# A change to a kernel

A Trainium2 kernel in raw Bass. Each change is traced through the code before it is run; then its result is given, and at the end why.

## The inputs

The reference program's inputs, by name, type and shape:

~~~text
x: float32 [8, 100, 256]
ctx_1024: float32 [8, 361, 256]
mask_Bx1x1xS2_bf1: bool [8, 1, 1, 361]
g_xattn: float32 [2]
g_ffn: float32 [2]
L0_xattn_Wq: float32 [256, 1024]
L0_xattn_Wkv: float32 [256, 2048]
L0_xattn_Wout: float32 [1024, 256]
L0_xattn_bout: float32 [256]
L0_ffn_w_ln1: float32 [256]
L0_ffn_Wq: float32 [256, 1024]
L0_ffn_Wkva: float32 [256, 64]
L0_ffn_Wkvb: float32 [32, 512]
L0_ffn_Wo: float32 [1024, 256]
L0_ffn_w_ln2: float32 [256]
L0_ffn_Wgate: float32 [256, 8]
L0_ffn_expert_bias: float32 [8]
L0_ffn_Wg: float32 [8, 256, 128]
L0_ffn_Wu: float32 [8, 256, 128]
L0_ffn_Wd: float32 [8, 128, 256]
L0_ffn_sWg: float32 [1, 256, 128]
L0_ffn_sWu: float32 [1, 256, 128]
L0_ffn_sWd: float32 [1, 128, 256]
L1_xattn_w_q: float32 [256, 256]
L1_xattn_b_q: float32 [256]
L1_xattn_w_k: float32 [256, 256]
L1_xattn_b_k: float32 [256]
L1_xattn_w_v: float32 [256, 256]
L1_xattn_b_v: float32 [256]
L1_xattn_w_o: float32 [256, 256]
L1_xattn_b_o: float32 [256]
L1_ffn_centroid: float32 [8, 256]
L1_ffn_Wg: float32 [8, 256, 684]
L1_ffn_bg: float32 [8, 684]
L1_ffn_W1: float32 [8, 256, 684]
L1_ffn_b1: float32 [8, 684]
L1_ffn_W2: float32 [8, 684, 256]
L1_ffn_b2: float32 [8, 256]
~~~

## The kernel

This version passes the check below. Parts that the changes do not touch are left out, as marked.

~~~python
from contextlib import ExitStack
import numpy as np
import concourse.bass as bass
from concourse import mybir
F32 = mybir.dt.float32
BF16 = mybir.dt.bfloat16
F32R = mybir.dt.float32r
U8 = mybir.dt.uint8
U32 = mybir.dt.uint32
ALU = mybir.AluOpType
ACT = mybir.ActivationFunctionType
AX_X = mybir.AxisListType.X
B, S, D = 8, 100, 256
KV = 361
KVE = KV + KV % 2
T = B * S
P = 128
KD = D // P
# ... lines 19 to 26 left out
E1, HID1 = 8, 684
GU1 = 4 * HID1
DN1 = 6 * D
HH = HID1 // 2
# ... lines 31 to 43 left out
def program(nc, t):
    with ExitStack() as ctx:
# ... lines 46 to 49 left out
        def part(name, shape, region, at, dt=F32R):
            return nc.alloc_sbuf_tensor_at(name, shape, dt, offset=base[region] + 4 * at)
        X = sb("X", [P, KD, T])
        Y = sb("Y", [P, KD, T])
        XC = sb("XC", [P, KD, T])
        SQ = sb("SQ", [P, KD, T])
        STD = sb("STD", [P, 2, HALF])
        CTX = sb("CTX", [P, 3, KD, KVE])
        RQ = sb("RQ", [P, 6400])
        RO = sb("RO", [P, 6400])
# ... lines 60 to 62 left out
        IDN = sb("IDN", [P, P])
# ... lines 64 to 69 left out
        COLS = sb("COLS", [P, 28])
        G4 = sb("G4", [P, 4])
        TG = sb("TG", [P, 4])
        GB = sb("GB", [P, 4])
        SM0 = sb("SM0", [P, 3, S])
        RT = sb("RT", [S, 14, B * 8])
        RTC = sb("RTC", [S, 8, B])
# ... lines 77 to 79 left out
        CENTS = sb("CENTS", [P, 64])
        M32 = sb("M32", [S, 2, 2, 32], F32R)
        MK8 = sb("MK8", [P, 91])
        MKF = sb("MKF", [P, KV])
        MKR = sb("MKR", [P, KVE], F32R)
        PS = ctx.enter_context(nc.psum_tensor("PS", [P, 8, 512], F32))
        def cut(region, at, n, parts=P):
            return region[0:parts, at:at + n]
# ... lines 88 to 90 left out
        VSB = cut(RW, 9392, 1200).rearrange("p (s c) -> p s c", s=3)
# ... lines 92 to 131 left out
        XL = part("XL", [P, KD, T], "RO", KD * T)
        HTH = part("HTH", [P, 3, HALF], "RO", 2 * KD * T)
        HTL = part("HTL", [P, 3, HALF], "RO", 2 * KD * T + 3 * HALF)
        WTS = part("WTS", [40, T], "SQ", 0)
# ... lines 136 to 142 stand in the diff
        VPF = cut(RQ, 3200, 3072, CH).rearrange("p (s c x) -> p s c x", s=2, c=3)
# ... lines 144 to 151 left out
        OT1 = part("OT1", [P, 2, T], "XC", 0, F32)
        PTC = WK[:, :, :].rearrange("p s c -> p (s c)")[0:CH].rearrange("p (s c q) -> p s c q", s=2, c=3)
        OPPOSITE, SUMS, UN = STD[:, 0, 0:2 * S], STD[:, 0, 2 * S:4 * S], STD[:, 1, 0:2 * S]
# ... lines 155 to 158 left out
        CENT2 = CENTS[:, 16:32].rearrange("p (k c) -> p k c", k=KD)
        CENTSQ = CENTS[:, 32:48].rearrange("p (k c) -> p k c", k=KD)
        CSQ = CENTS[0:S, 48:56]
        ASIDE = MKF[:, 0:16]
        PARTS6 = RT[:, 12, 0:6 * B].rearrange("p (b c) -> p b c", b=B)
        MOMENTS = RT[:, 13, 0:2 * B].rearrange("p (b c) -> p b c", b=B)
        SHIFTS, NORMSQ, RSTD = RT[:, 13, 2 * B:3 * B], RT[:, 13, 3 * B:4 * B], RTC[:, 7, :]
        RAW = [cut(RB, 0, GU1), cut(RB, 3840, GU1), cut(RQ, 0, GU1)]
        GUH = [part("GUH0", [P, 4, 2, HH], "RW", 0), part("GUH1", [P, 4, 2, HH], "RW", GU1)]
        GUL = [part("GUL0", [P, 4, 2, HH], "RW", 2 * GU1), part("GUL1", [P, 4, 2, HH], "RW", 3 * GU1)]
# ... lines 169 to 176 stand in the diff
        XB = part("XB", [P, 6, D], "Y", 0, F32)
        YO = part("YO", [P, 2, D], "RQ", GU1 + B * D, F32)
        XTH = part("XTH", [P, 2, KD, P], "SQ", 0)
        XTL = part("XTL", [P, 2, KD, P], "SQ", 2 * KD * P)
# ... lines 181 to 206 left out
        XROWS = nc.dram_tensor("token_rows", (T, D), F32, kind="Internal").ap()
# ... lines 208 to 212 left out
        FAR = RT[:, 9, 0:2 * B]
# ... lines 214 to 219 left out
        names = """x_loaded0 x_loaded1 averages_loaded constants_loaded vectors_loaded a_wq_loaded a_wkv_loaded
# ... lines 221 to 240 left out
            expert_weights_high_ready expert_weights_low_ready c_query_summed c_query_copied
# ... lines 242 to 249 stand in the diff
            weights_loaded2 down_loaded0 down_loaded1 hidden_turned rows_out_ready
            rows_added bias_rows_ready slot_rows_ready first_rows_set moe_turned
            moe_turned_copied router_result_ready""".split()
        sem = {n: ctx.enter_context(nc.semaphore(n)) for n in names}
        def half(n):
            return slice(n * HALF, (n + 1) * HALF)
        def tok(b):
            return slice(b * S, (b + 1) * S)
# ... lines 258 to 281 left out
            return w[:, :, i * (TI0 // 2) * P:(i + 1) * (TI0 // 2) * P]
# ... lines 283 to 288 stand in the diff
            def load(dst, src, name):
                sp.dma_start(dst, src).then_inc(sem[name], 16)
            load(AVG[:, :], t["avg"], "averages_loaded")
# ... lines 292 to 319 left out
            sp.wait_ge(sem["a_output_summed"], 4)
            sp.wait_ge(sem["a_heads_mixed"], TI0 * B)
# ... lines 322 to 328 stand in the diff
                if b >= 4:
                    sp.wait_ge(sem["c_values_summed"], 2 * (b - 3))
                slot = 3 if b % 4 == 3 else (B + b % 4) % 3
                load(context_c(b)[:, :, 0:KV], t["ctxT"][:, b, :, :], f"context_loaded{slot}")
            def store_keys(b):
                s = b % 2
                sp.wait_ge(sem["c_keys_low_ready"], 2 * b + 2)
                sp.dma_start(KSC[s].rearrange("(k p) n c -> p k n c", p=P),
                             KTHL[:, s, :, :, :].bitcast(F32)).then_inc(sem[f"c_keys_stored{s}"], 16)
            def load_keys(b):
# ... lines 339 to 342 left out
                    sp.wait_ge(sem["c_query_turned_up"], 16)
# ... lines 344 to 346 left out
                rows = 5 if b < 3 else 1
                sp.wait_ge(sem["mask_stored"], 16)
# ... lines 349 to 352 left out
            sp.wait_ge(sem["mask_ready"], 2)
            sp.dma_start(MSC, MKR[:, :].bitcast(F32)).then_inc(sem["mask_stored"], 16)
# ... lines 355 to 381 left out
            sp.wait_ge(sem["c_turned_scores_summed"], 12 * (B - 1))
            load_weights(1)
            load_weights(2)
            sp.wait_ge(sem["c_turned_scores_summed"], 12 * B)
            sp.wait_ge(sem["moe1_small_loaded"], 48)
# ... lines 387 to 399 stand in the diff
                if k + 4 < NBLK:
                    sp.wait_ge(sem["expert_weights_low_ready"], N0 + 2 * (k + 1) + 2)
                    load_weights(k + 4)
# ... lines 403 to 409 stand in the diff
            def mm(out, lhsT, rhs, start, stop):
                return pe.matmul(out, lhsT, rhs, start=start, stop=stop)
# ... lines 412 to 680 left out
            def project(b, part_):
# ... lines 682 to 689 left out
                        pe.wait_ge(sem["c_values_copied"], 2 * (b - 2))
# ... lines 691 to 700 left out
                else:
# ... lines 702 to 709 stand in the diff
                           k == 0, k == 1)
                if c:
                    m.then_inc(sem["c_values_summed"], 1)
            pe.wait_ge(sem["b_added_to_y"], 4)
            mixture(0, TILES0)
            pe.wait_ge(sem["c_weights_loaded"], 32)
# ... lines 716 to 718 left out
            for i in range(4):
                n, mo = divmod(i, 2)
                pe.wait_ge(sem["norm_done"], 8 + n + 1)
                pe.wait_ge(sem["moe_added_to_x"], 4)
                pe.wait_ge(sem["c_operands_ready"], 2)
# ... lines 724 to 726 left out
            def stack_queries(n):
                pe.wait_ge(sem["zeros_set"], 5)
                for pair in range(8):
                    i = 8 * n + pair
                    m_, at = divmod(pair, 4)
# ... lines 732 to 734 left out
                        pe.wait_ge(sem[("c_query_stacked_even", "c_query_stacked_odd")[(i - 3) % 2]], (i - 3) // 2 + 1)
# ... lines 736 to 738 left out
                       True).then_inc(sem["c_query_turned_up"], 1)
# ... lines 740 to 742 left out
            def scores(q, j):
# ... lines 744 to 747 left out
                    pe.wait_ge(sem["c_query_slots_ready"], 3 + 2 * b + 1)
                    pe.wait_ge(sem["c_query_low_ready"], 5)
                if i >= 2:
                    pe.wait_ge(sem["c_maximum_found"], i - 1)
                pair = 2 * g + j // 2
# ... lines 753 to 759 left out
                    pe.wait_ge(sem["c_query_stacked_even"], 8)
# ... lines 761 to 764 left out
            def turned_scores(q, c):
# ... lines 766 to 771 left out
                for x in range(2):
                    pair = 2 * g + x
# ... lines 774 to 776 left out
            def mix_v(q):
                b, g = divmod(q, 4)
                pe.wait_ge(sem["c_exp_taken"], 3 * q + 3)
# ... lines 780 to 792 stand in the diff
                        m = mm(PS[32 * j:32 * j + 32, 6, g * S:(g + 1) * S],
                               VPF[0:CHS[c], b % 2, c, at:at + 32],
                               PTC[0:CHS[c], q % 2, c, j * S:(j + 1) * S], c == 0, c == 2)
                m.then_inc(sem["c_heads_mixed"], 1)
            def fold_output():
                pe.wait_ge(sem["c_aside_ready"], 2)
                pe.wait_ge(sem["c_operands_ready"], 3)
                for k in range(KD):
# ... lines 801 to 807 stand in the diff
            def fold_centroids():
                pe.wait_ge(sem["router_operand_ready"], 2)
# ... lines 810 to 849 stand in the diff
                    scores(q + 2, 0)
                if 0 <= q < QUADS:
# ... lines 852 to 879 left out
                if q == -1:
# ... lines 881 to 895 stand in the diff
            for b in range(1, B):
# ... lines 897 to 913 left out
            def up1(k, j):
                pe.wait_ge(sem["expert_weights_low_ready"], N0 + 2 * k + j + 1)
                pe.wait_ge(sem["x_low_ready"], 2 + k + 1)
# ... lines 917 to 923 stand in the diff
                hi, lo = GUH[k % 2], GUL[k % 2]
                for c, name in enumerate(("gate_summed", "up_summed")):
                    out = PS[:, 2 * j + c, 0:HH]
                    at = c * HID1 + j * HH
# ... lines 928 to 941 left out
            def down1(k):
# ... lines 943 to 948 left out
                for x in range(6):
                    rows = HT1 if x else HT1 + 1
# ... lines 951 to 967 left out
        def _(act):
            def norm(i):
# ... lines 970 to 980 left out
                for n in range(2):
# ... lines 982 to 984 left out
                    act.activation(STD[:, n, :], PS[:, 4 + n, 0:HALF], ACT.Ln,
                                   bias=COLS[:, 15:16]).then_inc(sem["norm_log_taken"], 1)
                    act.wait_ge(sem["norm_log_taken"], 2 * i + n + 1)
                    act.activation(STD[:, n, :], STD[:, n, :], ACT.Exp, scale=-0.5).then_inc(sem["norm_rstd_ready"], 1)
            def add_bias(name, first, col, gate, done, slots):
                for i in range(4):
                    n, mo = divmod(i, 2)
# ... lines 992 to 1023 left out
                act.wait_ge(sem["zeros_set"], 1)
# ... lines 1025 to 1137 left out
                    act.wait_ge(sem["router_scores_shifted"], 2)
                    act.activation(RT[:, 0, :], RT[:, 0, :], ACT.Sqrt).then_inc(sem["router_function_taken"], 1)
                act.wait_ge(sem["router_scores_shifted"], (1, 3)[which])
                dst = RT[:, 0, :] if which == 0 else RTC[:, 2, :]
                act.activation(dst, dst, ACT.Exp).then_inc(sem["router_function_taken"], 1)
# ... lines 1143 to 1165 left out
            def copies(b, piece):
                if piece < 2:
# ... lines 1168 to 1170 left out
                    act.activation(KTHL[:, b % 2, piece, 0, 0:KV], PS[:, key_bank(b, piece), 0:KV], ACT.Identity,
                                       bias=COLS[:, 8 + piece:9 + piece]).then_inc(sem["c_keys_copied"], 1)
                    return
                if b >= 2:
                    act.wait_ge(sem["c_heads_mixed"], 4 * (b - 1))
                act.wait_ge(sem["zeros_set"], 6)
                act.wait_ge(sem["c_values_summed"], 2 * b + piece - 1)
# ... lines 1178 to 1183 left out
                act.copy(dst, src).then_inc(sem["c_values_copied"], 1)
# ... lines 1185 to 1189 left out
            def exp_c(q, c):
                act.wait_ge(sem["c_turned_scores_summed"], 3 * q + c + 1)
                if q >= 2:
                    act.wait_ge(sem["c_heads_mixed"], q - 1)
                act.activation(PTC[0:CHT[c], q % 2, c, :], PS[0:CHT[c], 2 + c, 0:4 * S],
                               ACT.Exp).then_inc(sem["c_exp_taken"], 1)
            def place_maxima(q):
# ... lines 1197 to 1199 left out
                for u in range(2):
# ... lines 1201 to 1207 stand in the diff
            for i in range(4):
                n, mo = divmod(i, 2)
                act.wait_ge(sem["c_query_summed"], i + 1)
                act.wait_ge(sem["c_operands_ready"], 2)
                act.activation(QCH[:, mo, half(n)], PS[:, i, 0:HALF], ACT.Identity,
                               bias=COLS[:, 6 + mo:7 + mo]).then_inc(sem["c_query_copied"], 1)
            def stack_even(n):
                for pair in range(0, 8, 2):
                    i = 8 * n + pair
                    act.wait_ge(sem["c_query_turned_up"], i + 1)
                    act.copy(QALL[0:96, pair, half(n)],
                             PS[0:96, 4 + i % 3, 0:HALF]).then_inc(sem["c_query_stacked_even"], 1)
            def weights_there(k):
                act.wait_ge(sem[f"weights_loaded{k % 3}"], 16 * (k // 3 + 1))
            def gu_high(k, j):
                weights_there(k)
                if k >= 2:
                    act.wait_ge(sem["up_summed"], N0 + 2 * (k - 2) + 2)
                act.copy(GUH[k % 2][:, :, j, :], raw_gu(k, j)).then_inc(sem["expert_weights_high_ready"], 1)
            stack_even(0)
            copies(1, 0)
# ... lines 1229 to 1243 stand in the diff
                    copies(b, 3)
# ... lines 1245 to 1258 left out
                if q == 14:
                    act.wait_ge(sem["moe1_small_loaded"], 16)
                    act.activation(CENTSQ, CENT, ACT.Square).then_inc(sem["c_aside_ready"], 1)
# ... lines 1262 to 1277 stand in the diff
                if k:
# ... lines 1279 to 1286 left out
            def hidden_high(k, j):
                act.wait_ge(sem["hidden_turned"], 2 * k + j + 1)
                if k:
                    act.wait_ge(sem["down_summed"], N0 + k)
# ... lines 1291 to 1306 stand in the diff
            for k in range(NBLK + 1):
# ... lines 1308 to 1322 left out
        def _(pool):
            pool.memset(VSB, 0.0).then_inc(sem["zeros_set"], 1)
# ... lines 1325 to 1357 left out
                                   ALU.mult).then_inc(sem["c_query_slots_ready"], 1)
# ... lines 1359 to 1361 left out
            pool.wait_ge(sem["c_query_slots_ready"], 2)
            pool.wait_ge(sem["c_weights_loaded"], 32)
            wq = W1A[:, 0, :, :]
            pool.tensor_scalar(wq, wq, 0.25, None, ALU.mult).then_inc(sem["c_operands_ready"], 1)
# ... lines 1366 to 1373 stand in the diff
            eye = IDN[:, :].rearrange("p (j x) -> p j x", j=4)
            pool.tensor_tensor(PICK[:, :, :, :].rearrange("p h j x -> p (h j) x"),
                               ONES[:, 0:96].unsqueeze(1).to_broadcast([P, 8, 96]),
                               COLS[:, 27:28].unsqueeze(2).to_broadcast([P, 8, 96]),
                               ALU.mult).then_inc(sem["zeros_set"], 1)
            pool.wait_ge(sem["zeros_set"], 2)
            for h, r in ((0, 0), (1, 1), (0, 2)):
                pool.tensor_copy(sel(h, r), eye).then_inc(sem["zeros_set"], 1)
            pool.wait_ge(sem["zeros_set"], 5)
            set_slots(2)
            pool.wait_ge(sem["c_query_slots_ready"], 3)
            pool.memset(VP, 1.0).then_inc(sem["zeros_set"], 1)
            def mask_queries(b):
                pool.wait_ge(sem["c_query_stacked_even"], 4 * (b // HB + 1))
# ... lines 1388 to 1393 left out
                                       ALU.mult).then_inc(sem["c_query_slots_ready"], 1)
            pool.wait_ge(sem["zeros_set"], 6)
# ... lines 1396 to 1399 left out
            pool.wait_ge(sem["router_operand_ready"], 2)
            pool.wait_ge(sem["gated_biases_ready"], 4)
            pool.tensor_tensor(ASIDE[:, 8:10], ASIDE[:, 8:10], GB[:, 2:4], ALU.add).then_inc(sem["c_operands_ready"], 1)
            pool.wait_ge(sem["c_operands_ready"], 4)
# ... lines 1404 to 1409 stand in the diff
            pool.wait_ge(sem["zeros_set"], 7)
            pool.memset(HTT1[96:P, 0, :], 1.0).then_inc(sem["zeros_set"], 1)
# ... lines 1412 to 1425 left out
            pool.wait_ge(sem["rows_stored"], 16)
            pool.wait_ge(sem["router_result_ready"], 5)
            gather_rows(0)
# ... lines 1429 to 1435 stand in the diff
                if k:
                    add_rows(k - 1)
        @block.vector
        def _(dve):
            chain = [0]
            def link(ins):
                chain[0] += 1
                ins.then_inc(sem["dve_step_done"], 1)
                dve.wait_ge(sem["dve_step_done"], chain[0])
            def norm(i):
# ... lines 1446 to 1453 left out
                for n in range(2):
# ... lines 1455 to 1460 left out
                    else:
                        for k in range(KD):
                            ins = dve.scalar_tensor_tensor(XC[:, k, half(n)], src[:, k, half(n)],
# ... lines 1464 to 1476 left out
            dve.wait_ge(sem["zeros_set"], 1)
            zeros = VSB[:, 0, 0:3 * KD].rearrange("p (s k c) -> p s k c", s=3, k=KD)
# ... lines 1479 to 1552 left out
                        dve.wait_ge(sem["zeros_set"], 1)
# ... lines 1554 to 1654 left out
                                      ALU.subtract).then_inc(sem["router_scores_shifted"], 1)
                    dve.wait_ge(sem["router_function_taken"], 1)
# ... lines 1657 to 1659 left out
                                      ALU.max).then_inc(sem["router_scores_shifted"], 1)
                    dve.wait_ge(sem["router_function_taken"], 2)
# ... lines 1662 to 1678 left out
                                      ALU.subtract).then_inc(sem["router_scores_shifted"], 1)
                    dve.wait_ge(sem["router_function_taken"], 3)
# ... lines 1681 to 1686 left out
                dve.tensor_copy(RTH[:, :], RT[:, 13, :]).then_inc(sem["router_operand_ready"], 1)
                dve.wait_ge(sem["router_operand_ready"], which + 1)
# ... lines 1689 to 1698 left out
            def mixture(which, tiles):
# ... lines 1700 to 1750 left out
                                          ALU.mult, ALU.add).then_inc(sem["mask_ready"], 1)
                    if which == 0 and i == 12:
                        dve.tensor_scalar(MKR[:, 0:KV], MKF[:, :], COLS[:, 23:24], COLS[:, 24:25],
                                          ALU.mult, ALU.add).then_inc(sem["mask_ready"], 1)
# ... lines 1755 to 1761 left out
                for i in range(4):
                    n, mo = divmod(i, 2)
# ... lines 1764 to 1789 left out
            for i in range(4):
                n, mo = divmod(i, 2)
                dve.wait_ge(sem["c_query_summed"], i + 1)
                dve.wait_ge(sem["c_operands_ready"], 2)
# ... lines 1794 to 1800 left out
                    dve.wait_ge(sem["c_query_turned_up"], i + 1)
# ... lines 1802 to 1804 left out
            dve.wait_ge(sem["c_query_stacked_even"], 4)
# ... lines 1806 to 1810 left out
            def top(q, j):
# ... lines 1812 to 1815 left out
                dve.tensor_reduce(SM1[:, q % 2, j:j + 1], PS[0:S, i % 2, 0:KVE], AX_X, ALU.max,
                                  negate=True).then_inc(sem["c_maximum_found"], 1)
            def split_maxima(q):
                top_ = SM1[:, q % 2, :].rearrange("p (x u) -> p x u", x=2)
                dve.wait_ge(sem["c_maximum_found"], 4 * q + 4)
# ... lines 1821 to 1823 left out
                link(dve.tensor_copy(M32[:, q % 2, :, 1:3], top_))
# ... lines 1825 to 1867 stand in the diff
                dve.tensor_tensor(GUL[k % 2][:, :, j, :], raw_gu(k, j), GUH[k % 2][:, :, j, :],
                                  ALU.subtract).then_inc(sem["expert_weights_low_ready"], 1)
            for q in range(-2, QUADS):
                b, g = divmod(q, 4)
                ahead = q + 2 < QUADS
# ... lines 1873 to 1885 stand in the diff
                    top(q + 2, 2)
# ... lines 1887 to 1890 left out
                if q == 26:
                    dve.wait_ge(sem["moe1_small_loaded"], 48)
                    dve.tensor_copy(PICKB[:, 0:E1], PICKED).then_inc(sem["router_result_ready"], 1)
                    dve.wait_ge(sem["c_turned_scores_summed"], 12 * 6)
# ... lines 1895 to 1914 stand in the diff
                    return RT[:, i, :].rearrange("p (b e) -> p b e", b=B)
                def wide(a):
                    return a.unsqueeze(2).to_broadcast([S, B, 8])
                each = lambda a, n: a.unsqueeze(2).to_broadcast([P, E1, n])
                dve.wait_ge(sem["norm_rstd_ready"], 11)
                dve.wait_ge(sem["c_statistics_found"], B)
                link(dve.scalar_tensor_tensor(NORMSQ, MOMENTS[:, :, 1], float(D), RSTD, ALU.mult, ALU.mult))
# ... lines 1922 to 1927 stand in the diff
                link(dve.tensor_scalar(RT[:, 0, :], RT[:, 0, :], 1e-12, None, ALU.max))
                for c in range(2):
                    src, top, one = (v(0), v(3))[c], RTC[:, 3 + c, :], v(1 + c)
                    ins = dve.tensor_reduce(top, src, AX_X, ALU.max)
                    if c:
                        ins.then_inc(sem["router_scores_shifted"], 1)
                        dve.wait_ge(sem["router_scores_shifted"], 2)
# ... lines 1935 to 1937 left out
                    link(dve.tensor_tensor(v(5), v(5), RANK[:, :].unsqueeze(1).to_broadcast([S, B, 8]), ALU.mult))
                    link(dve.tensor_reduce(RTC[:, 5, :], v(5), AX_X, ALU.max))
                    link(dve.tensor_tensor(one, v(5), wide(RTC[:, 5, :]), ALU.is_equal))
# ... lines 1941 to 1949 stand in the diff
                link(dve.tensor_reduce(FULL, STEP, AX_X, ALU.add))
                link(dve.tensor_tensor(FRONT, BEFORE, FULL.unsqueeze(1).to_broadcast([P, E1, E1]), ALU.mult))
# ... lines 1952 to 1961 left out
                link(dve.tensor_tensor(mine, both, v(3).unsqueeze(1).to_broadcast([S, 2, B, E1]), ALU.mult))
                link(dve.tensor_reduce(SLOTS, mine, AX_X, ALU.add))
# ... lines 1964 to 1969 stand in the diff
                                  HOME.rearrange("p (c b) k -> p c b k", c=2),
                                  TOKEN.unsqueeze(1).unsqueeze(3).to_broadcast([S, 2, B, NBLK]),
# ... lines 1972 to 1977 left out
                dve.wait_ge(sem["router_function_taken"], 3)
# ... lines 1979 to 2026 left out
            dve.wait_ge(sem["bias_rows_ready"], 1)
            dve.tensor_tensor(BROWS[32:40, :], BRAW[32:40], BROWS[32:40, :],
                              ALU.subtract).then_inc(sem["bias_rows_ready"], 1)
# ... lines 2030 to 2059 left out
def kernel(**inputs):
# ... lines 2061 to 2064 left out
    def rows(w):
# ... lines 2066 to 2068 left out
    arrays = {}
# ... lines 2070 to 2088 left out
    arrays["rank"] = np.tile(np.arange(8, 0, -1, dtype=f), (S, 1))
    arrays["ones"] = np.ones((P, S), f)
    cols = np.zeros((P, 28), f)
    for at, name in ((0, "L0_ffn_w_ln1"), (2, "L0_ffn_w_ln2"), (4, "L0_xattn_bout"), (6, "L1_xattn_b_q"),
                     (8, "L1_xattn_b_k"), (10, "L1_xattn_b_v"), (12, "L1_xattn_b_o")):
# ... lines 2094 to 2096 left out
    wo1 = np.zeros((4, 2, DH1, 2, D), f)
    bv1 = np.zeros((4, 2, DH1, 2), f)
    for g in range(4):
        for j in range(4):
# ... lines 2101 to 2107 stand in the diff
    for u in range(2):
# ... lines 2109 to 2142 left out
    for at, name in ((0, "L1_ffn_Wg"), (2 * HID1, "L1_ffn_W1")):
# ... lines 2144 to 2171 left out
        arrays[name] = v = np.ascontiguousarray(v)
# ... lines 2173 to 2178 left out
~~~

## The check

Each version is built for the chip and then run in the instruction-level simulator with its race detector on. The run must end, and the outputs must be finite and agree with the reference within bounds. A version can fail by a data race, a semaphore race, a deadlock, NaN or inf, wrong values, a read of memory that it has not written, or a refusal by the build. The simulator fills memory that was never written with NaN and refuses most reads of bytes that still belong to an earlier tile.

## Change 1, to the kernel above

~~~diff
--- before.py
+++ after.py
@@ -136,7 +136,10 @@
         WGT0 = cut(RW, 6912, 16).rearrange("p (k c) -> p k c", k=KD)
         W1A = cut(RW, 6928, 1536).rearrange("p (w k c) -> p w k c", w=3, k=KD)
         WO1 = cut(RW, 8464, 528).rearrange("p (c x) -> p c x", c=2)
-        WO1T = cut(SQ.rearrange("p k c -> p (k c)"), 0, 512).rearrange("p (k r) -> p k r", k=KD)
+        SQF = SQ.rearrange("p k c -> p (k c)")
+        WO1T = cut(SQF, 0, 512).rearrange("p (k r) -> p k r", k=KD)
+        MIXED, TURNER = cut(SQF, 512, 4 * S), cut(SQF, 912, 144)
+        CENTRED = [TURNER[:, 136:144], TURNER[:, 0:8]]
         QCH = part("QCH", [P, KD, T], "RQ", 0)
         QCL = part("QCL", [P, KD, T], "RQ", KD * T)
         VP = cut(RQ, 3200, 3072, CH).rearrange("p (s c h d) -> p s c h d", s=2, c=3, h=H1)
@@ -169,8 +172,9 @@
         DOWN = [cut(RB, 3840 + GU1 + DN1, DN1).rearrange("p (t c) -> p t c", t=6),
                 cut(RB, 3840 + GU1, DN1).rearrange("p (t c) -> p t c", t=6)]
         ROWS = part("ROWS", [S, B, D], "RO", 0, F32)
-        TOKENS = part("TOKENS", [S, B, 8 + D], "RO", B * D, F32)
-        DOTS, RESID = TOKENS[:, :, 0:8], TOKENS[:, :, 8:8 + D]
+        TOKENS = part("TOKENS", [S, B, 272], "RO", B * D, F32)
+        DOTS = TOKENS[:, :, P:P + 8]
+        RESID = TOKENS[:, :, :].rearrange("p b (k c) -> p b k c", k=KD)[:, :, :, 0:P]
         POSITION = part("POSITION", [S, 2 * B, P], "RQ", GU1)
         BRAW = cut(RO, 4224, 2 * HID1, 40)
         BROWS = part("BROWS", [P, 2 * HID1], "CTX", 0)
@@ -242,8 +246,8 @@
             c_keys_summed c_keys_copied c_keys_low_ready c_query_low_ready
             c_values_summed c_values_copied c_scores_summed c_maximum_found c_maxima_low_ready
             c_maxima_turned c_maxima_placed c_turned_scores_summed c_exp_taken c_heads_mixed
-            c_sums_inverted c_mixed_copied c_mixed_divided c_output_summed c_aside_summed
-            c_aside_ready c_rows_summed c_statistics_found mask_ready mask_stored c_query_turned_up c_query_stacked_even
+            c_sums_inverted c_mixed_copied c_mixed_divided c_output_summed c_sums_placed
+            c_aside_ready c_statistics_found mask_ready mask_stored c_query_turned_up c_query_stacked_even
             c_query_stacked_odd context_loaded3 c_query_slots_ready c_operands_ready
             c_keys_stored0 c_keys_stored1 c_keys_loaded0 c_keys_loaded1 c_keys_loaded2
             rows_copied rows_stored tokens_loaded weights_loaded0 weights_loaded1
@@ -283,6 +287,7 @@
         def raw_gu(k, j):
             return RAW[k % 3].rearrange("p (w j c) -> p w j c", w=4, j=2)[:, :, j, :]
         QUADS = 4 * B
+        ROWBANK = (7, 7, 7, 0, 1, 7, 0, 1)
         block = ctx.enter_context(nc.Block())
         @block.sync
         def _(sp):
@@ -322,7 +327,7 @@
             for dst, name in ((WGU0, "WGU0"), (WD0, "WD0"), (WGT0, "WGT0")):
                 load(dst, t[name], "moe0_weights_loaded")
             load(W1A, t["W1A"], "c_weights_loaded")
-            load(WO1[:, :, 8:8 + D], t["WO1"], "c_weights_loaded")
+            load(WO1, t["WO1"], "c_weights_loaded")
             for i in range(B, B + 3):
                 load_ctx(i)
             def load_context(b):
@@ -387,13 +392,14 @@
             load(BRAW, t["b1g"], "moe1_small_loaded")
             load_down(0)
             load_down(1)
+            sp.wait_ge(sem["rows_copied"], B)
+            sp.dma_start(XROWS.rearrange("(b s) c -> s b c", s=S), ROWS[:, :, :]).then_inc(sem["rows_stored"], 16)
+            sp.wait_ge(sem["c_aside_ready"], 2 + B)
+            out_rows = t["out"][0:T].rearrange("(b s) (k c) -> s b k c", s=S, k=KD)
+            for k in range(KD):
+                sp.dma_start(out_rows[:, :, k, :], RESID[:, :, k, :]).then_inc(sem["out_stored"], 16)
             sp.wait_ge(sem["expert_weights_low_ready"], N0 + 2)
             load_weights(3)
-            sp.wait_ge(sem["rows_copied"], B)
-            sp.dma_start(XROWS.rearrange("(b s) c -> s b c", s=S), ROWS[:, :, :]).then_inc(sem["rows_stored"], 16)
-            sp.wait_ge(sem["c_rows_summed"], B)
-            sp.dma_start(t["out"][0:T].rearrange("(b s) c -> s b c", s=S),
-                         RESID).then_inc(sem["out_stored"], 16)
             for k in range(NBLK - 1):
                 if k + 4 == E1:
                     sp.wait_ge(sem["router_result_ready"], 9)
@@ -403,7 +409,7 @@
                 if k:
                     sp.wait_ge(sem["down_summed"], N0 + k)
                     load_down(k + 1)
-            sp.wait_ge(sem["out_stored"], 16)
+            sp.wait_ge(sem["out_stored"], 32)
             sp.wait_ge(sem["rows_added"], 16 * NBLK)
         @block.tensor
         def _(pe):
@@ -702,8 +708,6 @@
                     pe.wait_ge(sem["c_keys_low_ready"], 2 * min(b + 3, B))
                 if c == 2:
                     pe.wait_ge(sem["c_values_copied"], 2 * b + 1)
-                if b == B - 1:
-                    pe.wait_ge(sem["c_aside_ready"], 3)
                 at = (c % 2) * D
                 for k in range(KD):
                     m = mm(PS[0:CHV[c], 7, at:at + D], ctx_[:, k, CH0[c]:CH0[c] + CHV[c]], W1A[:, 2, k, :],
@@ -780,13 +784,11 @@
                 if g == 0:
                     pe.wait_ge(sem["c_values_copied"], 2 * b + 2)
                     if b > 0:
-                        pe.wait_ge(sem["c_mixed_copied"], 2 * b)
+                        pe.wait_ge(sem["c_mixed_copied"], b)
                 if (b, g) == (4, 0):
                     fold_output()
                 if (b, g) == (5, 0):
                     fold_centroids()
-                if b == 6:
-                    dot_residual(g)
                 for c in range(3):
                     for j in range(4):
                         at = 32 * (4 * g + j) - 16 * (g % 2)
@@ -801,7 +803,7 @@
                     mm(PS[:, 6, 400:408], AVG[:, :], CENT2[:, k, :], k == 0, k == KD - 1)
                 for mo in range(KD):
                     for c in range(2):
-                        mm(PS[:, 6, 408 + mo:409 + mo], WO1[:, c, 8 + mo * P:8 + (mo + 1) * P], COLS[:, 16 + c:17 + c],
+                        mm(PS[:, 6, 408 + mo:409 + mo], WO1[:, c, 136 * mo:136 * mo + P], COLS[:, 16 + c:17 + c],
                            c == 0, c == 1)
                 for k in range(KD):
                     mm(PS[0:S, 6, 416:424], ONES[:, 0:S], CENTSQ[:, k, :], k == 0, k == KD - 1)
@@ -810,40 +812,38 @@
                 pe.wait_ge(sem["moe1_small_loaded"], 32)
                 for c in range(2):
                     for k in range(KD):
-                        mm(PS[:, 6, 400 + 8 * c:408 + 8 * c], WO1T[:, k, c * P:(c + 1) * P], CENT2[:, k, :],
+                        mm(PS[:, 6, 400 + 8 * c:408 + 8 * c], WO1T[:, k, c * P:(c + 1) * P], CENTRED[k],
                            k == 0, k == KD - 1)
-            def dot_residual(g):
-                pe.wait_ge(sem["c_operands_ready"], 6)
-                for b in (2 * g, 2 * g + 1):
-                    for k in range(KD):
-                        mm(PS[0:S, 6, 400 + 8 * b:408 + 8 * b], X[:, k, tok(b)], CENT2[:, k, :], k == 0, k == KD - 1)
-            def turn_residual(i):
-                pe.wait_ge(sem["c_operands_ready"], 6)
-                pe.wait_ge(sem["c_values_copied"], 16 if i else 14)
-                if i:
-                    pe.wait_ge(sem["c_aside_ready"], 2 + i)
-                for x in range(2):
-                    for k in range(KD):
-                        at = (2 * x + k) * P
-                        m = pe.transpose(PS[0:S, 7, at:at + P], X[:, k, tok(2 * i + x)], IDN[:, :])
-                m.then_inc(sem["c_aside_summed"], 1)
+            def rows_free(b):
+                pe.wait_ge(sem["router_operand_ready"], 3)
+                pe.wait_ge(sem["c_operands_ready"], 7)
+                if b == 0:
+                    pe.wait_ge(sem["c_values_copied"], 2 * B)
+                elif b in (3, 4):
+                    pe.wait_ge(sem["c_maximum_found"], 4 * QUADS)
+                else:
+                    pe.wait_ge(sem["c_aside_ready"], (0, 3, 4, 0, 0, 5, 6, 7)[b])
             def project_out(b):
+                rows_free(b)
                 pe.wait_ge(sem["c_mixed_divided"], b + 1)
-                pe.wait_ge(sem["router_operand_ready"], 3)
-                if b < 2:
-                    pe.wait_ge(sem["c_maximum_found"], 4 * QUADS)
-                elif b == 2:
-                    pe.wait_ge(sem["c_aside_ready"], 6)
-                else:
-                    pe.wait_ge(sem["c_rows_summed"], b - 2)
+                out = PS[0:S, ROWBANK[b], 0:264]
                 for c in range(2):
-                    m = mm(PS[0:S, (0, 1, 7)[b % 3], 0:8 + D], OT1[:, c, tok(b)], WO1[:, c, :], c == 0, c == 1)
+                    mm(out, OT1[:, c, tok(b)], WO1[:, c, :], c == 0, False)
+                mm(out[:, 0:136], X[:, 0, tok(b)], TURNER[:, 8:144], False, False)
+                mm(out[:, 128:264], X[:, 1, tok(b)], TURNER[:, 0:136], False, True).then_inc(sem["c_output_summed"], 1)
+            def project_last_out(b):
+                rows_free(b)
+                out = PS[0:S, ROWBANK[b], 0:264]
+                mm(out[:, 0:136], X[:, 0, tok(b)], TURNER[:, 8:144], True, False)
+                mm(out[:, 136:264], X[:, 1, tok(b)], TURNER[:, 8:136], False, False)
+                mm(out[:, 128:136], X[:, 1, tok(b)], TURNER[:, 0:8], False, False)
+                pe.wait_ge(sem["c_mixed_divided"], b + 1)
+                for c in range(2):
+                    m = mm(out, OT1[:, c, tok(b)], WO1[:, c, :], False, c == 1)
                 m.then_inc(sem["c_output_summed"], 1)
             for q in range(-2, QUADS + 1):
                 b, g = divmod(q, 4)
                 ahead = q + 2 < QUADS
-                if q == QUADS:
-                    project_out(4)
                 if 0 <= q < QUADS:
                     turned_scores(q, 0)
                 if ahead:
@@ -881,15 +881,14 @@
                     project(2, 2)
                     project(2, 3)
                     project(0, 6)
-                if q in (24, 28, 29, 30):
-                    turn_residual((q - 24) if q == 24 else q - 27)
+                if q in (28, 29):
+                    project_out(q - 28)
                 if q in (30, 31):
-                    project_out(2 * q - 60)
-                    project_out(2 * q - 59)
-            project_out(5)
+                    project_out(2 * q - 58)
+                    project_out(2 * q - 57)
             project_out(6)
-            project_out(7)
-            pe.wait_ge(sem["c_rows_summed"], 6)
+            project_last_out(7)
+            pe.wait_ge(sem["c_aside_ready"], 8)
             pe.wait_ge(sem["router_result_ready"], 4)
             mm(PS[:, 5, 0:B * 8], TRI[:, S:S + P], RTH[:, :], True, True).then_inc(sem["router_scores_summed"], 1)
             mm(PS[0:S, 7, 0:B * 8], TRI[:, 0:S], RTH[:, :], True, False)
@@ -917,7 +916,7 @@
                 if k:
                     pe.wait_ge(sem["hidden_ready"], N0 + 2 * k + j - 1)
                 else:
-                    pe.wait_ge(sem["c_rows_summed"], B)
+                    pe.wait_ge(sem["c_aside_ready"], 2 + B)
                     pe.wait_ge(sem["bias_rows_ready"], 2)
                 if k == E1:
                     pe.wait_ge(sem["router_result_ready"], 10)
@@ -1201,7 +1200,7 @@
                     act.activation(QST[b % 3][96:P, 2 * g:2 * g + 2, u, :], src, ACT.Identity,
                                    scale=COLS[0:32, 25 + u:26 + u]).then_inc(sem["c_maxima_placed"], 1)
             def invert_sums(b):
-                act.wait_ge(sem["c_mixed_copied"], 2 * b + 1)
+                act.wait_ge(sem["c_sums_placed"], b + 1)
                 act.activation(SUMS, SUMS, ACT.Ln).then_inc(sem["c_sums_inverted"], 1)
                 act.wait_ge(sem["c_sums_inverted"], 2 * b + 1)
                 act.activation(SUMS, SUMS, ACT.Exp, scale=-1.0).then_inc(sem["c_sums_inverted"], 1)
@@ -1229,15 +1228,14 @@
             copies(1, 1)
             copies(2, 0)
             stack_even(1)
-            def copy_residual(i):
-                act.wait_ge(sem["c_aside_summed"], i + 1)
+            def copy_tokens(b):
+                act.wait_ge(sem["c_output_summed"], b + 1)
                 act.wait_ge(sem["c_query_slots_ready"], 2 + 2 * B)
-                act.copy(RESID[:, 2 * i:2 * i + 2, :],
-                         PS[0:S, 7, :].rearrange("p (x c) -> p x c", x=2)).then_inc(sem["c_aside_ready"], 1)
+                act.copy(TOKENS[:, b, 0:264], PS[0:S, ROWBANK[b], 0:264]).then_inc(sem["c_aside_ready"], 1)
             for q in range(-1, QUADS):
                 b, g = divmod(q, 4)
-                if q in (25, 29, 30, 31):
-                    copy_residual((q - 25) if q == 25 else q - 28)
+                if q >= 29:
+                    copy_tokens(q - 29)
                 if q >= 0:
                     exp_c(q, 0)
                 if g == 0:
@@ -1262,16 +1260,20 @@
                     act.activation(CENT2, CENT, ACT.Copy, scale=-2.0).then_inc(sem["c_aside_ready"], 1)
                 if q in (26, 29):
                     gu_high(0, (q - 26) // 3)
+            for b in (3, 4, 5):
+                copy_tokens(b)
             invert_sums(B - 1)
+            copy_tokens(6)
             act.wait_ge(sem["c_statistics_found"], B)
             act.activation(RSTD, MOMENTS[:, :, 1], ACT.Ln, bias=COLS[0:S, 15:16]).then_inc(sem["norm_log_taken"], 1)
             act.wait_ge(sem["norm_log_taken"], 11)
             act.activation(RSTD, RSTD, ACT.Exp, scale=-0.5).then_inc(sem["norm_rstd_ready"], 1)
+            copy_tokens(7)
             act.preload_act_table_set("sqrt_and_others")
             act.wait_ge(sem["norm_rstd_ready"], 11)
             act.wait_ge(sem["c_statistics_found"], B + 1)
             for b in range(B):
-                act.activation(ROWS[:, b, :], RESID[:, b, :], ACT.Identity, bias=SHIFTS[:, b:b + 1],
+                act.activation(ROWS[:, b, :].rearrange("p (k c) -> p k c", k=KD), RESID[:, b, :, :], ACT.Identity, bias=SHIFTS[:, b:b + 1],
                                scale=RSTD[:, b:b + 1]).then_inc(sem["rows_copied"], 1)
             def gated1(k, j):
                 act.wait_ge(sem["gate_summed"], N0 + 2 * k + j + 1)
@@ -1291,16 +1293,16 @@
                 act.copy(HTT1[0:HT1, 3 * j:3 * j + 3, :],
                          PS[0:HT1, 5 + j, 0:3 * P].rearrange("p (x c) -> p x c",
                                                              x=3)).then_inc(sem["hidden_high_ready"], 1)
-            act.wait_ge(sem["moe1_small_loaded"], 64)
-            act.wait_ge(sem["zeros_set"], 7)
-            act.copy(BROWS[0:40, 0:2 * HID1], BRAW).then_inc(sem["bias_rows_ready"], 1)
-            gu_high(1, 0)
             act.wait_ge(sem["router_scores_shifted"], 2)
             act.activation(FAR, pairs(TOPS), ACT.Sqrt).then_inc(sem["router_function_taken"], 1)
             act.preload_act_table_set("exp_and_others")
             act.wait_ge(sem["router_scores_shifted"], 3)
             act.activation(RTC[:, 2, :], RTC[:, 2, :], ACT.Exp).then_inc(sem["router_function_taken"], 1)
             act.preload_act_table_set("silu_and_others")
+            act.wait_ge(sem["moe1_small_loaded"], 64)
+            act.wait_ge(sem["zeros_set"], 7)
+            act.copy(BROWS[0:40, 0:2 * HID1], BRAW).then_inc(sem["bias_rows_ready"], 1)
+            gu_high(1, 0)
             gu_high(1, 1)
             act.wait_ge(sem["zeros_set"], 8)
             tokens_high(0)
@@ -1366,8 +1368,7 @@
             pool.tensor_scalar(COLS[:, 6:8], COLS[:, 6:8], 0.25, None,
                                ALU.mult).then_inc(sem["c_operands_ready"], 1)
             pool.wait_ge(sem["gates_ready"], 1)
-            pool.tensor_scalar(WO1[:, :, 8:8 + D], WO1[:, :, 8:8 + D], TG[:, 1:2], None,
-                               ALU.mult).then_inc(sem["c_operands_ready"], 1)
+            pool.tensor_scalar(WO1, WO1, TG[:, 1:2], None, ALU.mult).then_inc(sem["c_operands_ready"], 1)
             pool.wait_ge(sem["moe_added_to_x"], 4)
             pool.wait_ge(sem["c_operands_ready"], 2)
             sel = lambda h, r: PICK[:, h, :, 32 * r:32 * r + 32]
@@ -1404,6 +1405,7 @@
             for k in range(KD):
                 pool.tensor_scalar(X[:, k, :], X[:, k, :], ASIDE[:, 8 + k:9 + k], None,
                                    ALU.add).then_inc(sem["c_operands_ready"], 1)
+            pool.tensor_copy(TURNER[:, 8:136], IDN[:, :]).then_inc(sem["c_operands_ready"], 1)
             pool.wait_ge(sem["c_values_summed"], 2 * B)
             pool.memset(BROWS[:, :].bitcast(F32), 0.0).then_inc(sem["zeros_set"], 1)
             pool.wait_ge(sem["c_heads_mixed"], QUADS)
@@ -1429,7 +1431,7 @@
             gather_rows(1)
             gather_rows(2)
             pool.wait_ge(sem["router_result_ready"], 6)
-            pool.wait_ge(sem["out_stored"], 16)
+            pool.wait_ge(sem["out_stored"], 32)
             for k in range(NBLK + 1):
                 if k + 3 < NBLK:
                     gather_rows(k + 3)
@@ -1825,43 +1827,44 @@
                 dve.tensor_tensor(M32[:, q % 2, :, 3:5], top_, M32[:, q % 2, :, 1:3],
                                   ALU.subtract).then_inc(sem["c_maxima_low_ready"], 1)
             LOWER, UPPER = COLS[:, 21:22], COLS[:, 22:23]
-            def outs(b):
+            pair = lambda a: a.rearrange("p (c s) -> p c s", c=2)
+            sides = lambda a: a.rearrange("p (c o s) -> p c o s", c=2, o=2)
+            def copy_mixed(b):
                 dve.wait_ge(sem["c_heads_mixed"], 4 * (b + 1))
-                if b:
-                    dve.wait_ge(sem["c_mixed_divided"], b)
-                mixed = PS[:, 6, 0:4 * S].rearrange("p (c o s) -> p c o s", c=2, o=2)
-                pair = lambda a: a.rearrange("p (c s) -> p c s", c=2)
-                link(dve.tensor_scalar(pair(OPPOSITE), mixed[:, :, 0, :], UPPER, None, ALU.mult))
-                link(dve.scalar_tensor_tensor(pair(OPPOSITE), mixed[:, :, 1, :], LOWER, pair(OPPOSITE), ALU.mult, ALU.add))
-                dve.stream_shuffle(SUMS, OPPOSITE, [q ^ 16 for q in range(32)]).then_inc(sem["c_mixed_copied"], 1)
-                link(dve.tensor_scalar(pair(UN), mixed[:, :, 0, :], LOWER, None, ALU.mult))
                 if b == 4:
                     link(dve.tensor_copy(ASIDE[:, 0:10], PS[:, 6, 400:410]))
                     dve.tensor_copy(CSQ, PS[0:S, 6, 416:424])
                 if b == 5:
-                    dve.tensor_scalar(WO1[:, :, 0:8], PS[:, 6, 400:416].rearrange("p (c e) -> p c e", c=2), TG[:, 1:2],
+                    dve.tensor_scalar(WO1[:, :, P:P + 8], PS[:, 6, 400:416].rearrange("p (c e) -> p c e", c=2), TG[:, 1:2],
                                       None, ALU.mult).then_inc(sem["router_operand_ready"], 1)
-                if b == 6:
-                    dve.tensor_copy(DOTS, PS[0:S, 6, 400:464].rearrange("p (b e) -> p b e", b=B))
-                dve.scalar_tensor_tensor(pair(UN), mixed[:, :, 1, :], UPPER, pair(UN), ALU.mult,
-                                         ALU.add).then_inc(sem["c_mixed_copied"], 1)
-                if b == 4:
-                    dve.tensor_tensor(CENT2, CENT2, ASIDE[:, 0:8].unsqueeze(1).to_broadcast([P, KD, 8]),
-                                      ALU.subtract).then_inc(sem["router_operand_ready"], 1)
+                dve.tensor_copy(MIXED, PS[:, 6, 0:4 * S]).then_inc(sem["c_mixed_copied"], 1)
+            def place_sums(b, mixed):
+                if b < B - 1:
+                    dve.wait_ge(sem["c_mixed_copied"], b + 1)
+                if b:
+                    dve.wait_ge(sem["c_mixed_divided"], b)
+                link(dve.tensor_scalar(pair(OPPOSITE), mixed[:, :, 0, :], UPPER, None, ALU.mult))
+                link(dve.scalar_tensor_tensor(pair(OPPOSITE), mixed[:, :, 1, :], LOWER, pair(OPPOSITE), ALU.mult, ALU.add))
+                dve.stream_shuffle(SUMS, OPPOSITE, [q ^ 16 for q in range(32)]).then_inc(sem["c_sums_placed"], 1)
+            def pack_values(b, mixed):
+                link(dve.tensor_scalar(pair(UN), mixed[:, :, 0, :], LOWER, None, ALU.mult))
+                link(dve.scalar_tensor_tensor(pair(UN), mixed[:, :, 1, :], UPPER, pair(UN), ALU.mult, ALU.add))
+            def centre_centroids():
+                for k in range(KD):
+                    ins = dve.tensor_tensor(CENTRED[k], CENT2[:, k, :], ASIDE[:, 0:8], ALU.subtract)
+                ins.then_inc(sem["router_operand_ready"], 1)
             def divide(b):
                 dve.wait_ge(sem["c_sums_inverted"], 2 * b + 2)
-                dve.wait_ge(sem["c_mixed_copied"], 2 * b + 2)
                 dve.wait_ge(sem["c_query_summed"], 4)
-                pair = lambda a: a.rearrange("p (c s) -> p c s", c=2)
                 dve.tensor_tensor(OT1[:, :, tok(b)], pair(UN), pair(SUMS), ALU.mult).then_inc(sem["c_mixed_divided"], 1)
-            def add_rows_in(b):
-                dve.wait_ge(sem["c_output_summed"], b + 1)
-                dve.wait_ge(sem["c_aside_ready"], 3 + b // 2)
-                dve.tensor_tensor(TOKENS[:, b, :], PS[0:S, (0, 1, 7)[b % 3], 0:8 + D], TOKENS[:, b, :],
-                                  ALU.add).then_inc(sem["c_rows_summed"], 1)
             def statistics(b):
-                dve.wait_ge(sem["c_rows_summed"], b + 1)
-                link(dve.bn_stats(PARTS6[:, b, :], RESID[:, b, :]))
+                if b < B - 1:
+                    dve.wait_ge(sem["c_aside_ready"], 3 + b)
+                    rows = RESID[:, b, :, :]
+                else:
+                    dve.wait_ge(sem["c_output_summed"], B)
+                    rows = PS[0:S, ROWBANK[b], 0:272].rearrange("p (k c) -> p k c", k=KD)[:, :, 0:P]
+                link(dve.bn_stats(PARTS6[:, b, :], rows))
                 dve.bn_aggr(MOMENTS[:, b, :], PARTS6[:, b, :]).then_inc(sem["c_statistics_found"], 1)
             def gu_low(k, j):
                 dve.wait_ge(sem["expert_weights_high_ready"], N0 + 2 * k + j + 1)
@@ -1873,13 +1876,6 @@
                 if ahead:
                     top(q + 2, 0)
                     top(q + 2, 1)
-                if g == 0 and b >= 2:
-                    divide(b - 2)
-                if g == 1 and b >= 1:
-                    outs(b - 1)
-                if q == 29:
-                    dve.wait_ge(sem["c_values_summed"], 2 * B)
-                    gu_low(0, 0)
                 if g in (1, 2) and 0 <= b and b + 3 < B:
                     keys_lo(b + 3, g - 1)
                 if ahead:
@@ -1895,20 +1891,28 @@
                     dve.tensor_copy(TRI[:, :], TRIANGLE)
                 if q == -2:
                     stack_odd(1)
-            for b in (0, 1):
-                add_rows_in(b)
-            for b in (0, 1):
+                if b >= 1:
+                    if g == 0:
+                        copy_mixed(b - 1)
+                    if (b, g) == (5, 0):
+                        centre_centroids()
+                    if g == 1:
+                        place_sums(b - 1, sides(MIXED))
+                    if q == 29:
+                        dve.wait_ge(sem["c_values_summed"], 2 * B)
+                        gu_low(0, 0)
+                    if g == 2:
+                        pack_values(b - 1, sides(MIXED))
+                    if g == 3:
+                        divide(b - 1)
+            for b in (0, 1, 2):
                 statistics(b)
-            divide(B - 2)
-            for b in (2, 3):
-                add_rows_in(b)
-                statistics(b)
-            outs(B - 1)
-            add_rows_in(4)
-            statistics(4)
+            dve.wait_ge(sem["c_heads_mixed"], 4 * B)
+            place_sums(B - 1, sides(PS[:, 6, 0:4 * S]))
+            pack_values(B - 1, sides(PS[:, 6, 0:4 * S]))
+            statistics(3)
             divide(B - 1)
-            for b in (5, 6, 7):
-                add_rows_in(b)
+            for b in (4, 5, 6, 7):
                 statistics(b)
             def route():
                 def v(i):
@@ -1922,6 +1926,7 @@
                 dve.scalar_tensor_tensor(SHIFTS, MOMENTS[:, :, 0], -1.0, RSTD, ALU.mult,
                                          ALU.mult).then_inc(sem["c_statistics_found"], 1)
                 link(dve.tensor_tensor(NORMSQ, NORMSQ, RSTD, ALU.mult))
+                dve.wait_ge(sem["c_aside_ready"], 2 + B)
                 link(dve.tensor_tensor(v(0), DOTS, wide(RSTD), ALU.mult))
                 link(dve.tensor_tensor(v(6), wide(NORMSQ), CSQ.unsqueeze(1).to_broadcast([S, B, 8]), ALU.add))
                 link(dve.tensor_tensor(v(0), v(0), v(6), ALU.add))
@@ -1941,9 +1946,6 @@
                     if c == 0:
                         link(dve.scalar_tensor_tensor(RT[:, 3, :], RT[:, 1, :], NEG, RT[:, 0, :], ALU.mult, ALU.add))
                 dve.tensor_tensor(RTH[:, :], RT[:, 1, :], RT[:, 2, :], ALU.add).then_inc(sem["router_result_ready"], 1)
-                dve.wait_ge(sem["router_function_taken"], 2)
-                dve.tensor_tensor(RTC[:, 2, :], FAR[:, B:2 * B], FAR[:, 0:B],
-                                  ALU.subtract).then_inc(sem["router_scores_shifted"], 1)
                 dve.wait_ge(sem["router_scores_summed"], 2)
                 link(dve.tensor_reduce(COUNT, PS[:, 5, 0:B * 8].rearrange("p (b e) -> p e b", b=B), AX_X, ALU.add))
                 link(dve.tensor_tensor(STEP, each(COUNT, 6), LIMITS, ALU.is_gt))
@@ -1964,6 +1966,9 @@
                 link(dve.tensor_scalar(OPENS, SLOTS, 0.5 - P / 2, GRID, ALU.add, ALU.add))
                 dve.scalar_tensor_tensor(SLOTS, OPENS, -GRID, SLOTS, ALU.add, ALU.subtract)
                 along = lambda a, n: a.unsqueeze(2).to_broadcast([S, 2 * B, n])
+                dve.wait_ge(sem["router_function_taken"], 2)
+                dve.tensor_tensor(RTC[:, 2, :], FAR[:, B:2 * B], FAR[:, 0:B],
+                                  ALU.subtract).then_inc(sem["router_scores_shifted"], 1)
                 link(dve.tensor_tensor(HOME, STARTS[0:S].unsqueeze(1).to_broadcast([S, 2 * B, NBLK]),
                                        along(pairs(OPENS), NBLK), ALU.is_equal))
                 dve.tensor_tensor(NAMED[:, :, :].rearrange("p (c b) k -> p c b k", c=2),
@@ -2101,7 +2106,9 @@
             at = heads1[g, j] * DH1
             wo1[j, g % 2, :, g // 2] = a["L1_xattn_w_o"].T[at:at + DH1]
             bv1[j, g % 2, :, g // 2] = a["L1_xattn_b_v"][at:at + DH1]
-    arrays["WO1"] = wo1.reshape(P, 2, D)
+    wo1x = np.zeros((P, 2, KD, 136), f)
+    wo1x[:, :, :, 0:P] = wo1.reshape(P, 2, KD, P)
+    arrays["WO1"] = wo1x.reshape(P, 2, 272)[:, :, 0:264]
     arrays["WO1T"] = wo1.reshape(P, 2, KD, P).transpose(3, 2, 1, 0).reshape(P, KD, 2 * P)
     cols[:, 16:18] = bv1.reshape(P, 2)
     cols[96, 20] = 1.0
~~~

### Trace

1. Hunks in order.
- Views: WO1T at SQ 0:512, MIXED 512:912, TURNER 912:1056, CENTRED at TURNER 136:144 and 0:8. TOKENS becomes [S, B, 272], with DOTS at 128:136 and RESID as two 128-wide blocks.
- Semaphores: `c_sums_placed` is new; `c_aside_summed` and `c_rows_summed` go. ROWBANK is new.
- SP: whole-WO1 load; the rows and out stores move before `load_weights(3)`; out is two DMAs, so 32.
- PE: residual turning and dots become matmuls in `project_out` and `project_last_out`; `rows_free` is new.
- ACT: `copy_tokens` replaces `copy_residual`; ROWS reads 3-D; the sqrt/exp pair moves ahead of `gu_high(1, 0)`.
- Pool: whole-WO1 scale, TURNER identity copy, `out_stored` 32.
- DVE: `outs` splits into `copy_mixed`, `place_sums` and `pack_values`; `statistics` changes; the router shift moves later.
- Host: WO1 is padded to 264 columns per c.

2. Space. SQ holds 1600 elements, and TURNER ends at 1056. TOKENS spans RO 2048 to 2048 + 8·272 = 4224, where BRAW starts: they touch without overlap. The last written element is 2048 + 7·272 + 264 = 4216. WO1 is 2·264 = 528, its cut. All fit.

3. Layout. Host rows have data 0:128, zeros 128:136, data 136:264. `fold_output` takes `136*mo:136*mo+P`, giving 0:128 and 136:264. DVE fills `WO1[:, :, P:P + 8]`. DOTS and RESID use the same columns, so values line up.

4. Accumulation. In `project_out`, `mm(out, ..., c == 0, False)` starts all 264 columns. `X[:, 0]` with `TURNER[:, 8:144]` adds identity to 0:128 and CENTRED[0] to 128:136. `X[:, 1]` with `TURNER[:, 0:136]` adds CENTRED[1] to 128:136 and identity to 136:264. In the last version the start covers 0:136 and clears the bank's bits. Columns 136:264 then meet clear bits and overwrite, 128:136 accumulates, and OT1 adds everywhere. The Trainium skill's page on PSUM states these rules: `first_mm` clears bits over the 2 KiB bank, and a later matmul overwrites or adds by the bit. The sums are right.

5. Are row banks reused too early? `c_aside_ready` is 2 after q = 14, and `copy_tokens(b)` makes it 3 + b. Bank 7 serves b = 0, 1, 2, 5, with waits of `c_values_copied` 16, then 3, 4, 5. Banks 0 and 1 serve 3 and 4 after `c_maximum_found` 128, then 6 waits for 6 and 7 waits for 7. The router's write to bank 7 waits for 8, which is copy 5. Every reuse is ordered.

6. TURNER. Pool's count: 1 `wq`, 2 COLS, 3 WO1, 4 ASIDE, 5 and 6 X, 7 TURNER. `rows_free` waits for 7 and for `router_operand_ready` 3. That semaphore goes 1 in layer 0, 2 in `centre_centroids` (q = 20), 3 at the WO1 fill (q = 24). `fold_centroids` waits for 2. All TURNER columns exist before b = 0.

7. DVE attention chain. `copy_mixed(b-1)` at g = 0 waits for `c_heads_mixed` 4b and gives `c_mixed_copied` b, which PE's next (b, 0) mix expects. `place_sums` waits on its own `c_mixed_copied` b + 1, and each RAW step in `pack_values` is linked, so the wait removed from `divide` is covered. For b = 7 bank 6 is read directly after `c_heads_mixed` 32. The place of `invert_sums` within the loop is left out; the printed order shows no cycle.

8. Loop end. PE q = 28 issues project_out(0), and ACT copies it at q = 29. PE q = 29 issues b = 1 after count 3; q = 30 issues 2 and 3, and 2 needs count 4 from ACT at the head of q = 30; q = 31 issues 4 and 5. Project 6 needs `divide(6)` at DVE q = 31. This advances without a cycle.

9. Do `statistics(7)` and `copy_tokens(7)` read bank 1 together? ACT first does `act.wait_ge(sem["c_statistics_found"], B)`, which follows `bn_aggr` for b = 7. They are ordered. DVE reads DOTS only after `c_aside_ready` 10, and SP reads RESID only after 10.

10. RESID is now written by ACT itself, then read by ACT in the ROWS loop. Is that read ordered? For b = 6: `copy_tokens(6)` precedes the Ln that makes `norm_log_taken` 11, and ACT waits for 11, so rows 0 to 6 are covered. For b = 7 the order is Exp (`norm_rstd_ready` 11), `copy_tokens(7)` (`c_aside_ready` 10), preload, wait `norm_rstd_ready` 11, wait `c_statistics_found` 9, then the reads. Count 11 comes from the Exp, issued before the copy. Count 9 comes from DVE's SHIFTS instruction, whose waits are `norm_rstd_ready` 11 and `c_statistics_found` 8. DVE's `dve.wait_ge(sem["c_aside_ready"], 2 + B)` stands after it. `statistics(7)` reads PSUM, so it does not wait for that copy either.

11. So no semaphore path runs from the write of `TOKENS[:, 7, 0:264]` to the read of `RESID[:, 7, :, :]`. Is same-engine order enough? The Trainium skill's VectorE page warns that a same-engine read-after-write needs a semaphore and reports a stale ScalarE accumulator operand. The kernel itself waits on its own increments between dependent ACT instructions, as in `act.wait_ge(sem["norm_log_taken"], 11)` and `invert_sums`. Seven other ROWS activations and a table preload lie between. The ScalarE page counts a drain with a table switch, but whether the detector treats a preload as ordering is not shown. Nothing in the waits covers this pair.

12. Remaining places. The moved shift reads FAR at RT slot 9 after more DVE work; where `both`, `mine` and SLOTS lie is left out. ACT waits for shift 3, DVE needs PE's scores for it, and PE needs `router_result_ready` 4, given earlier: the printed lines show no cycle. The out DMAs give 32, matching both waiters. `bn_stats` on a [S, 2, 128] view is new; the Trainium skill does not say whether it is legal.

13. The one fault found is ACT's unsynchronised read of RESID row 7 after its own copy, present on every schedule because no wait refers to count 10 before it. The forecast is a data race report at the ROWS activation for b = 7, with doubt only over the preload acting as a fence.

Verdict before the run: it fails with a data race (chance of passing: 27 in 100).

### Result

The version failed with a data race.

~~~text
RaceCondition: Single-core race (core 0)
READ(TOKENS_88) without proper synchronization with prior op WRITE(TOKENS_88) which is Activation instruction #599, but this READ is only synchronized with Activation instructions through #598.
Prior Instruction I-7578 : ACT TensorCopy wait:S[c_query_slots_ready]>=18 out=[dt.float32@TOKENS_88_set+1904:[[2176, 100], [1, 264]]] in=[dt.float32@PS_set+512:[[4096, 100], [1, 264]]]  update:S[c_aside_ready]++1
Current Instruction I-7589 : ACT Activation out=[dt.float32@ROWS_87_set+1792:[[2048, 100], [1, 256]]] in=[dt.float32@TOKENS_88_set+1904:[[2176, 100], [136, 2], [1, 128]], dt.float32@RT_set+855:[[896, 100], [1, 1]], dt.float32@RTC_set+63:[[64, 100], [1, 1]], 0] func=ActivationFunctionType.Identity  update:S[rows_copied]++1
~~~

## Trying a fix

Steps 10 and 11 found it. Activation instruction #599, I-7578, is `copy_tokens(7)`: offset 1904 is 7·272. I-7589 is the ROWS read of that row, synchronized only through #598. ACT needs count `2 + B` of `c_aside_ready` before the ROWS loop.

~~~diff
--- before.py
+++ after.py
@@ -1273,4 +1273,5 @@
             act.wait_ge(sem["norm_rstd_ready"], 11)
             act.wait_ge(sem["c_statistics_found"], B + 1)
+            act.wait_ge(sem["c_aside_ready"], 2 + B)
             for b in range(B):
                 act.activation(ROWS[:, b, :].rearrange("p (k c) -> p k c", k=KD), RESID[:, b, :, :], ACT.Identity, bias=SHIFTS[:, b:b + 1],
~~~

Count 10 is reached only when `copy_tokens(7)` completes, so all eight RESID rows are ordered before the ROWS reads. Every increment it counts is issued earlier on ACT, so the wait adds no cycle. The remaining risk lies in what the first fault hid: the moved FAR subtraction, whose neighbouring RT slots are partly left out, the reordered `gu_high(1, 0)`, and the output bounds. Chance of passing: 77 in 100.

The patched version passed the check.

The run confirms that waiting for count `2 + B` of `c_aside_ready` removes the reported race; the patched version was not run on a chip. The patch cures the fault, because that count includes the increment of `copy_tokens(7)` itself. It keeps the whole change and gives up only the start of ROWS activations for earlier rows before that copy completes. The moved FAR subtraction and `gu_high(1, 0)` brought no failure.

## Why change 1 failed

The deciding rule is the detector's, as its report shows: an ACT read needs synchronization with a prior ACT write to the same bytes, and issue order is not enough. In the earlier kernel DVE's `add_rows_in` finished RESID and `statistics` waited for `c_rows_summed`, so `c_statistics_found` 9 covered row 7.

The Trainium skill's VectorE page agrees that same-engine read-after-write needs a semaphore, but its stale reads concern consecutive ops and vanish with one intervening DVE op. Here seven ROWS activations and a table preload intervene, so harm on a chip is unsettled and not run.

The trace in hindsight. The forecast before the run of the change was right. Steps 10 and 11 decided it.

Step 2 is false in "The last written element is 2048 + 7·272 + 264 = 4216": 4216 is the exclusive end, and the last element written is 4215. The span to 4224 stands.

Step 11's doubt is settled: the preload did not order the pair for the detector. The 3-D `bn_stats` operand questioned in step 12 stands unchanged in the patched version, which settles it for the build and simulator only. Steps 7 and 12 left the place of `invert_sums` and the buffers of `both`, `mine` and SLOTS to lines not printed; the patched version has the same code there and passed. No second fault showed.

To carry over. When a change moves the last write of a buffer onto the engine that later reads it, or makes a step between the two read something else than that buffer, check that some wait ahead of the read still follows from the final write's completion. The increment may be that of the write itself or of a later compute instruction on the same engine, as `norm_log_taken` 11 covers rows 0 to 6 here.
